# A change to a kernel

A Trainium2 kernel in raw Bass. Each change is traced through the code before it is run; then its result is given, and at the end why.

## The inputs

The reference program's inputs, by name, type and shape:

~~~text
L0_attn_x: float32 [8, 1024, 256]
L0_attn_Wa: float32 [256, 16]
L0_attn_ba: float32 [16]
L0_attn_We: float32 [256, 16]
L0_attn_be: float32 [16]
L0_attn_Wi: float32 [256, 256]
L0_attn_Wo: float32 [256, 256]
L0_attn_Wv: float32 [256, 256]
L0_attn_Wout: float32 [256, 256]
L0_attn_chi: float32 [16]
L0_attn_beta_p: float32 [16]
L0_attn_iv_p: float32 [16]
L0_attn_ov_p: float32 [16]
L0_ffn_wqkv: float32 [2, 256, 1536]
L0_ffn_q_scale: float32 [2, 64]
L0_ffn_k_scale: float32 [2, 64]
L0_ffn_wo: float32 [2, 512, 256]
L0_ffn_ln_g: float32 [2, 256]
L0_ffn_ln_b: float32 [2, 256]
L0_ffn_w1: float32 [2, 256, 1364]
L0_ffn_b1: float32 [2, 1364]
L0_ffn_w2: float32 [2, 682, 256]
L0_ffn_b2: float32 [2, 256]
L0_c: float32 [8, 256]
L0_wmod: float32 [256, 1536]
~~~

## The kernel

This version passes the check below. Parts that the changes do not touch are left out, as marked.

~~~python
from contextlib import ExitStack
import numpy as np
import concourse.bass as bass
from concourse import mybir
F32 = mybir.dt.float32
BF16 = mybir.dt.bfloat16
ALU = mybir.AluOpType
ACT = mybir.ActivationFunctionType
AX = mybir.AxisListType
P = 128
B, T, D = 8, 1024, 256
NT = T // P
DC = D // P
# ... lines 14 to 28 left out
NEXT = -(-(NU * MU - AHEAD) // 4)
CV_BANKS = (4, 5, 0, 1)
STATS = 4 * NT + 6
# ... lines 32 to 37 stand in the diff
FC = -(-HID // P)
FR = HID - (FC - 1) * P
LN_EPS = 1e-5
MASKED = -1e25
FREE = 1
SET_SILU, SET_ANGLE, SET_MOD, SET_ALL, ID_ALL = 3, 7, 23, 37, 7
def build(nc, x, Wa, ba, We, be, Wi, Wo, Wv, Wout, Wout_sw, head_vec, sgn, wqkv, q_scale, k_scale,
          wo, ln_g, ln_b, w1, b1, w2, b2, c, wmod, rope, mask, out):
    mod_d = nc.dram_tensor("mod_d", (B, 6 * D), F32, kind="Internal").ap()
    tab_d = nc.dram_tensor("tab_d", (NT, P, LAYERS * 4 * LD), F32, kind="Internal").ap()
    x1_d = nc.dram_tensor("x1_d", (B, T, D), F32, kind="Internal").ap()
    parts_d = nc.dram_tensor("parts_d", (2, PART, D, T), BF16, kind="Internal").ap()
    ctx = ExitStack()
    with ctx:
# ... lines 52 to 63 left out
        wqkv_sb = res("wqkv_sb", [P, LAYERS, DC, 3 * INNER])
        wo_sb = res("wo_sb", [P, LAYERS, INNER // P, D])
        w1_sb = res("w1_sb", [P, LAYERS, DC, 2 * HID])
        w2_sb = res("w2_sb", [P, LAYERS, FC, D])
        b1_sb = res("b1_sb", [P, LAYERS, 2, FC])
# ... lines 69 to 73 left out
        with ExitStack() as scope_a:
            tmp = nested(scope_a)
            modA = tmp("modA", [P, 3, D])
# ... lines 77 to 81 left out
            with ExitStack() as scope:
                tmp = nested(scope)
                wmod_sb = tmp("wmod_sb", [P, DC, 6 * D])
                cT = tmp("cT", [P, DC, B])
                ce = tmp("ce", [P, DC, B])
                modsb = tmp("modsb", [B, 6 * D])
                sg = tmp("sg", [B, 2, D])
# ... lines 89 to 94 left out
                scl = tmp("scl", [P, LAYERS, 4, LD])
                tabs = tmp("tabs", [P, NT, LAYERS, 4, LD])
# ... lines 97 to 111 left out
            den = tmp("den", [P, NT // NH, G])
        vt, cvT = hn, hT
        with ExitStack() as scope:
# ... lines 115 to 121 stand in the diff
                mask=tmp(f"mask_s{s}", [P, 2 * P]),
                x1n=tmp(f"x1n_s{s}", [P, 6]),
                uT=tmp(f"uT_s{s}", [P, LAYERS, 2 * P + 4]),
                big=tmp(f"big_s{s}", [P, LH, 2 * P]),
                pT=tmp(f"pT_s{s}", [P, LH, 2, P]),
                qz=tmp(f"qz_s{s}", [P, LH, P]),
                kT=tmp(f"kT_s{s}", [P, LAYERS, LH // 2, 2 * P]),
                v=tmp(f"v_s{s}", [P, LAYERS, 2, INNER]),
                oT=tmp(f"oT_s{s}", [P, INNER // P, P]),
                ush=tmp(f"ush_s{s}", [P, P]),
                crow=tmp(f"crow_s{s}", [1, LAYERS, P]),
# ... lines 133 to 145 left out
            ) | {"bk": 4 * s} for s in range(2)]
        psum = ctx.enter_context(nc.psum_tensor("psum", [P, 8, HALF], F32))
# ... lines 148 to 155 left out
        s_set_out = sem("s_set_out")
        s_x_in = sem("s_x_in")
        s_mod_in = sem("s_mod_in")
# ... lines 159 to 194 left out
        s_xs0_in = sem("s_xs0_in")
        s_xs_in = sem("s_xs_in")
        s_tab_in = sem("s_tab_in")
        s_zero = sem("s_zero")
        for s in range(2):
            S[s].update({"s_" + n: sem(f"s{s}_{n}") for n in (
                "mask_in ln0_ag ln0_rs ln0 uT_ps carry uT qkv sq vev ssum "
                "rn rope kn qkT_ps qz kT s_ps sm exp rz pn pT_ps pT o_ps oT kvprev "
                "wo_ps u1 sh_ps sh ub ln_ag ln_rs hl hl_ps hlT g_ps gelu act w2_ps u2 "
                "oo out").split()})
        X, Y = S
        def half(l, it, do, prev=True):
            before = (1 - l, it - 1 if l == 0 else it)
            for step in ("Xw2 Ys2 XuT Ys3 Xq01 Yp Xq2a Ywoa Ywob Xt Ysh Xq2b Xs0 Xs1 Xs2 Yh Xs3 Yw1a Yw1b "
                         "Xp | Yw2 Xwoa YuT Xwob Yq0a Xsh Yq0b Yq2a Xh Yq2b Xw1a Yt Xw1b Ys0 Ys1").split():
                if step == "|":
                    prev, before = True, (l, it)
                elif step[0] == "X":
# ... lines 213 to 218 stand in the diff
                tile(next(tiles))
            for q in range(AHEAD):
# ... lines 221 to 228 left out
        def _(sp):
# ... lines 230 to 235 left out
            def x_load(dst, b):
                return sp.dma_start(dst[:].unsqueeze(1), x.rearrange("b (t p) d -> p b t d", p=P)[:, bass.ds(b, 1)])
            x_load(hn, 0).then_inc(s_x_in, 16)
            with nc.allow_non_contiguous_dma("small set-up vectors"):
# ... lines 240 to 247 left out
                for l in range(LAYERS):
                    for n, v in ((0, q_scale), (1, k_scale)):
                        load(scl[:, l, n, :], v[l].partition_broadcast(P))
                        load(scl[:, l, 2 + n, 0:LD // 2], v[l, LD // 2:LD].partition_broadcast(P))
                        load(scl[:, l, 2 + n, LD // 2:LD], v[l, 0:LD // 2].partition_broadcast(P))
                load(wi_sb[:, 0], Wi.rearrange("(k p) n -> p k n", p=P))
                load(wi_sb[:, 1], Wo.rearrange("(k p) n -> p k n", p=P))
                load(wvea[:, :, 0:D], Wv.rearrange("(k p) n -> p k n", p=P))
                load(wvea[:, :, D:D + H], We.rearrange("(k p) n -> p k n", p=P))
# ... lines 257 to 265 stand in the diff
                sp.dma_start(tab_d.rearrange("t p (l n) -> l p t n", l=LAYERS)[l],
# ... lines 267 to 276 stand in the diff
                modulation(b)
                sp.wait_ge(s_vg, b * (2 * NG))
                sp.nop(nofuse=True)
                x_load(hn, b).then_inc(s_x_in, 16)
            def split_out(b):
# ... lines 282 to 287 left out
                for k in range(4):
                    sp.wait_ge(s_parts_out[k], FREE + b * 32 + 32)
                    sp.nop(nofuse=True)
            def stacks(b, g, prev=True):
# ... lines 292 to 297 left out
                for qk, order in ((0, PAIRS_Q), (1, PAIRS_K)):
                    for s, part in enumerate(order):
# ... lines 300 to 316 left out
            def x1_out(b):
                sp.wait_ge(s_x1, FREE + b * NT + NT)
                sp.nop(nofuse=True)
                sp.dma_start(x1_d.rearrange("b (t p) d -> p b t d", p=P)[:, bass.ds(b, 1)], xr[:].unsqueeze(1)).then_inc(s_x1_out, 16)
            def batch(b, more):
                for u in range(1, NU):
# ... lines 323 to 325 left out
                    if u == NU - 4 and more:
                        next_x(b + 1)
                if more:
                    split_out(b + 1)
                    stacks(b + 1, 0)
                    stacks(b + 1, 1)
                    maxima_in(b + 1, 0)
# ... lines 333 to 339 stand in the diff
                stacks(0, g, prev=False)
            maxima_in(0, 0)
            with nc.allow_non_contiguous_dma("small set-up vectors"):
                for l in range(LAYERS):
# ... lines 344 to 348 left out
                    for n in range(2):
                        o = n * HID
                        load_f(b1_sb[:, l, n, 0:FC - 1], b1[l, o:o + (FC - 1) * P].rearrange("(k p) -> p k", p=P))
                        load_f(b1_sb[0:FR, l, n, FC - 1:FC], b1[l, o + (FC - 1) * P:o + HID].unsqueeze(1))
                    load_f(b2_sb[:, l], b2[l].partition_broadcast(P))
                    load_f(lnv[:, l, 0], ln_g[l].rearrange("(k p) -> p k", p=P))
                    load_f(lnv[:, l, 1], ln_b[l].rearrange("(k p) -> p k", p=P))
            with sp.Fori(0, B - 1) as b:
                batch(b, True)
# ... lines 358 to 407 stand in the diff
        @block.tensor
        def _(pe):
# ... lines 410 to 412 left out
            for n in range(3):
                for k in range(DC):
                    mm = pe.matmul(psum[0:B, n, :], cT[:, k, :], wmod_sb[:, k, n * HALF:(n + 1) * HALF],
# ... lines 416 to 471 left out
            def st(b, e, pair):
                u, kc = e // NT, e % NT
                if kc == 0 and pair == 0:
                    pe.wait_ge(s_m_in[u % 2], FREE + b * (48 * NG) + 48 * (u // 2 + 1))
                if 2 * e + pair >= 2:
                    pe.wait_ge(s_exp, b * (NU * 16) + (2 * e + pair - 1))
# ... lines 478 to 504 left out
            def out_tile(b, t):
# ... lines 506 to 509 left out
                if t >= 2:
                    pe.wait_ge(s_x1, FREE + b * NT + t - 1)
# ... lines 512 to 515 left out
            def start(b, last=None):
                interleave(lambda q: score_job(b, q), lambda t: last is not None and out_tile(last, t),
                           lambda: maxima(b, 0))
                if last is not None:
                    pe.wait_ge(s_x1, FREE + last * NT + NT)
                st(b, 0, 0)
                st(b, 0, 1)
            def batch(b, more):
                for e in range(NU * NT):
                    u, kc = e // NT, e % NT
                    jobs = range(min(AHEAD + 4 * e, NU * MU), min(AHEAD + 4 * e + 4, NU * MU))
                    ahead = e - NEXT
# ... lines 528 to 575 left out
            def w2_block(w, l, n):
                bk = w["bk"]
                hid = w["pT"][:].rearrange("p h k n -> p (h k) n")
                pe.wait_ge(w["s_act"], n * FC + FC)
                for cc in range(FC):
                    rows = P if cc < FC - 1 else FR
                    mm = pe.matmul(psum[:, bk, 0:D], hid[0:rows, cc, :], w2_sb[0:rows, l, cc, :],
                                   start=(cc == 0), stop=(cc == FC - 1))
                mm.then_inc(w["s_w2_ps"], 1)
            def blk(name, w, l, it, prev=True):
                n, bk = it * 2 + l, w["bk"]
# ... lines 587 to 589 left out
                elif name == "uT":
                    src = w["u0"] if l == 0 else w["u"]
                    if l == 0:
                        pe.wait_ge(w["s_ln0"], it * 3 + 3)
# ... lines 594 to 610 left out
                elif name == "t":
                    qk = w["big"][:].rearrange("p h n -> p (h n)")
                    pe.wait_ge(w["s_kn"], n + 1)
# ... lines 614 to 645 left out
                elif name in ("woa", "wob"):
                    if name == "woa":
                        pe.wait_ge(w["s_oT"], n + 1)
                    half_k = INNER // P // 2
                    for k in range(half_k) if name == "woa" else range(half_k, 2 * half_k):
                        mm = pe.matmul(psum[:, bk + 1, 0:D], w["oT"][:, k, :], wo_sb[:, l, k, :],
                                       start=(k == 0), stop=(k == INNER // P - 1))
                    if name == "wob":
                        mm.then_inc(w["s_wo_ps"], 1)
                elif name == "sh":
                    pe.wait_ge(w["s_u1"], n + 1)
                    pe.matmul(psum[:, bk + 2, 0:P], turned[:], w["u"][:, P:D], start=True, stop=True) \
                        .then_inc(w["s_sh_ps"], 1)
                elif name == "h":
                    pe.wait_ge(w["s_hl"], n * 2 + 2)
                    for k in range(DC):
                        mm = pe.transpose(psum[:, bk, k * P:(k + 1) * P], w["hl"][:, k * P:(k + 1) * P], ident[:])
                    mm.then_inc(w["s_hl_ps"], 1)
                elif name in ("w1a", "w1b"):
                    if name == "w1a":
                        pe.wait_ge(w["s_hlT"], n * 2 + 2)
                    for m in range(2 * FC - 2) if name == "w1a" else range(2 * FC - 2, 2 * FC):
                        cc, rows = m % FC, P if m % FC < FC - 1 else FR
                        col = (HID if m < FC else 0) + cc * P
                        for k in range(DC):
                            mm = pe.matmul(psum[0:rows, bk + 1 + m // 4, (m % 4) * P:(m % 4 + 1) * P],
                                           w1_sb[:, l, k, col:col + rows], w["hlT"][:, k, :],
                                           start=(k == 0), stop=(k == DC - 1))
                        if m % 4 == 3:
# ... lines 675 to 694 stand in the diff
            act.activation(ce[:], cT[:], ACT.Exp, scale=-1.0).then_inc(s_set_act, 1)
            act.activation(he[:, 0:3], hv[:, 0:3], ACT.Exp, scale=-1.0).then_inc(s_set_act, 1)
# ... lines 697 to 712 left out
            def batch(b, more):
                for e in range(NU * NT):
                    for pair in range(2):
                        act.wait_ge(s_st_ps, b * (NU * 16) + (2 * e + pair + 1))
                        if e >= 2:
                            act.wait_ge(s_pv, b * (NU * NT) + (e - 1))
                        act.activation(pr[:, e % 2, 2 * pair:2 * pair + 2, :], psum[:, 2 * pair:2 * pair + 2, :],
# ... lines 720 to 723 left out
                if more:
# ... lines 725 to 736 left out
            def blk(name, w, l, it):
                n, bk = it * 2 + l, w["bk"]
# ... lines 739 to 743 left out
                elif name == "V":
                    act.wait_ge(w["s_qkv"], n * 2 + 2)
                    act.wait_ge(w["s_kvprev"], FREE + it * 4)
                    act.activation(w["v"][:, l, 1, :], psum[:, bk + 2, :], ACT.Copy).then_inc(w["s_vev"], 1)
# ... lines 748 to 754 left out
                elif name == "E":
                    for h in range(LH):
                        if h % 4 == 0:
                            act.wait_ge(w["s_sm"], n * 4 + (h // 4 * 2 + 2))
# ... lines 759 to 762 left out
                elif name == "C":
# ... lines 764 to 768 left out
                    act.activation(w["oT"][:].rearrange("p a n -> p (a n)"), psum[:, bk, :], ACT.Copy) \
                        .then_inc(w["s_oT"], 1)
                elif name == "H":
                    act.wait_ge(w["s_hl_ps"], n + 1)
                    for k in range(DC):
                        act.activation(w["hlT"][:, k, :], psum[:, bk, k * P:(k + 1) * P], ACT.Identity,
                                       scale=lnv[:, l, 0, k:k + 1], bias=lnv[:, l, 1, k:k + 1]).then_inc(w["s_hlT"], 1)
                elif name == "D":
                    gl = w["pT"][:].rearrange("p h k n -> p (h k) n")
                    for cc in range(FC):
# ... lines 779 to 781 left out
                        act.activation(gl[0:rows, cc, :], psum[0:rows, bk + 1 + cc // 4, (cc % 4) * P:(cc % 4 + 1) * P],
                                       ACT.Gelu, bias=b1_sb[0:rows, l, 1, cc:cc + 1]).then_inc(w["s_gelu"], 1)
            def turn(l, it, prev=True):
                before = (1 - l, it - 1 if l == 0 else it)
                if prev:
                    blk("E", Y, *before)
                blk("A", X, l, it)
                if prev:
                    blk("C", Y, *before)
                blk("B", X, l, it)
                blk("V", X, l, it)
                blk("E", X, l, it)
                if prev:
                    blk("D", Y, *before)
                blk("C", X, l, it)
                blk("A", Y, l, it)
                blk("H", X, l, it)
                blk("V", Y, l, it)
# ... lines 800 to 815 stand in the diff
            def link(ins):
                chain[0] += 1
# ... lines 818 to 835 left out
            link(dve.tensor_tensor(cT[:], cT[:], ce[:], ALU.mult))
# ... lines 837 to 840 left out
            link(dve.tensor_scalar(hc[:, 2], he[:, 0], float(np.pi), None, ALU.mult))
            link(dve.tensor_scalar(hc[:, 3], hc[:, 2], -1.0, float(np.pi / 2), ALU.mult, ALU.add))
            assert chain[0] == SET_ANGLE
            link(dve.tensor_tensor(hc[:, 0], he[:, 1], he[:, 2], ALU.mult))
            link(dve.tensor_tensor(hc[:, 0], hc[:, 0], he[:, 3], ALU.mult))
# ... lines 846 to 874 left out
            def split_block(b, n):
                c0, ps = b * (4 * BLOCKS), psum[:, 6 + n % 2, :]
                dve.wait_ge(s_proj, b * BLOCKS + n + 1)
                dve.wait_ge(s_parts_out[n % 4], FREE + b * 32 + 16 * (n // 4))
# ... lines 879 to 893 left out
            def gates(b):
# ... lines 895 to 898 left out
                dve.tensor_scalar(zt[:, :, H:NEA], zt[:, :, H:NEA], 1e-8, None, ALU.mult).then_inc(s_gate, 1)
            def maximum(b, q):
                u, m, kh = q // MU, (q % MU) // NH, q % NH
                dve.wait_ge(s_s_ps, b * (NU * MU) + (q + 1))
                dve.tensor_reduce(mx[:, u % 2, m, kh:kh + 1], psum[:, 6 + kh, :], AX.X, ALU.max).then_inc(s_max, 1)
# ... lines 904 to 917 left out
            def rows(b, u):
                dve.wait_ge(s_mT_ps, b * NU + u + 1)
                dve.wait_ge(s_m_in[u % 2], FREE + b * (48 * NG) + 48 * (u // 2))
                dve.tensor_copy(mrow[:, u % 2, :], bank_bf16(4 + u % 2)[0:PART * TU, 0:P]).then_inc(s_mrow, 1)
            def normalise(b, u):
# ... lines 923 to 928 left out
                dve.tensor_tensor(den[:], ov[:, :, :, DH + 1], zt[:, t0:t0 + nt, H + G * g:H + G * (g + 1)], ALU.mult).then_inc(s_den, 1)
# ... lines 930 to 948 left out
            def batch(b, more):
                for e in range(NU * NT):
# ... lines 951 to 961 left out
                    if more:
# ... lines 963 to 973 left out
                if more:
# ... lines 975 to 979 left out
                if more:
                    gates(b + 1)
                    start(b + 1, last=b)
# ... lines 983 to 985 left out
            dve.wait_ge(s_mod_in, 16)
            dve.wait_ge(s_ln1, LN1_ALL)
# ... lines 988 to 993 stand in the diff
                split_block(0, n)
            logits(0, False)
            gates(0)
            start(0)
            with dve.Fori(0, B - 1) as b:
                batch(b, True)
            batch(B - 1, False)
            def ln0(w, s, t, it):
                x1 = xs[:, s, bass.ds(t, 1), :].rearrange("p o d -> p (o d)")
                dve.bn_stats(w["x1n"][:], x1).then_inc(w["s_ln0_ag"], 1)
                dve.wait_ge(w["s_ln0_ag"], it * 2 + 1)
                dve.nop(nofuse=True)
                dve.bn_aggr(w["mv0"][:], w["x1n"][:]).then_inc(w["s_ln0_ag"], 1)
            def ln0_end(w, s, t, it):
                x1 = xs[:, s, bass.ds(t, 1), :].rearrange("p o d -> p (o d)")
                dve.wait_ge(w["s_ln0_rs"], it * 2 + 2)
                dve.tensor_scalar(w["u0"][:], x1, w["mv0"][:, 0:1], w["rs0"][:], ALU.subtract, ALU.mult).then_inc(w["s_ln0"], 1)
                dve.wait_ge(w["s_ln0"], it * 3 + 1)
                dve.tensor_tensor(w["u0"][:], w["u0"][:], modF[:, s, 1], ALU.mult).then_inc(w["s_ln0"], 1)
                dve.wait_ge(w["s_ln0"], it * 3 + 2)
                dve.tensor_tensor(w["u0"][:], w["u0"][:], modF[:, s, 0], ALU.add).then_inc(w["s_ln0"], 1)
            def finish_layer(w, l, n):
                dve.wait_ge(w["s_w2_ps"], n + 1)
                dve.wait_ge(w["s_ub"], n + 1)
                dve.tensor_tensor(w["u"][:], psum[:, w["bk"], 0:D], w["u"][:], ALU.add).then_inc(w["s_u2"], 1)
            def finish(w, s, t, it):
# ... lines 1020 to 1029 stand in the diff
                    if prev:
                        finish_layer(w, 1 - l, n - 1)
# ... lines 1032 to 1038 stand in the diff
                elif name == "A2":
                    sq = w["pT"][:].rearrange("p h k n -> p (h k n)")[:, 0:2 * INNER].rearrange("p (h d) -> p h d", d=LD)
                    qk = psum[:, bk:bk + 2, :].rearrange("p a (h d) -> p a h d", d=LD)
                    rot = flat[:, 0:2 * INNER].rearrange("p (a h d) -> p a h d", a=2, d=LD)
                    rs = flat[:, 2 * INNER:4 * INNER].rearrange("p (a h d) -> p a h d", a=2, d=LD)
                    dve.wait_ge(s_tab_in, it * 16 + 16)
                    dve.wait_ge(w["s_sq"], n + 1)
                    dve.tensor_reduce(w["ss"][:], sq, AX.X, ALU.add).then_inc(w["s_ssum"], 1)
                    dve.tensor_tensor(rot, qk, tab[:, l, 0:2].unsqueeze(2).broadcast_to([P, 2, LH, LD]), ALU.mult) \
                        .then_inc(w["s_rope"], 1)
                    hd = LD // 2
                    for lo, hi in ((0, hd), (hd, 0)):
                        ins = dve.tensor_tensor(rs[:, :, :, lo:lo + hd], qk[:, :, :, hi:hi + hd],
                                                tab[:, l, 2:4, lo:lo + hd].unsqueeze(2).broadcast_to([P, 2, LH, hd]), ALU.mult)
# ... lines 1053 to 1058 left out
                    dve.tensor_tensor(rot[:, 1], rot[:, 1], w["rn"][:, LH:2 * LH].unsqueeze(2).broadcast_to([P, LH, LD]), ALU.mult) \
                        .then_inc(w["s_kn"], 1)
                elif name == "B1":
                    dve.wait_ge(w["s_qkT_ps"], n * 2 + 2)
                    dve.wait_ge(w["s_kvprev"], FREE + it * 4)
                    dve.tensor_copy(w["kT"][:, l, :, P:2 * P], psum[:, bk + 1, :].rearrange("p (m q) -> p m q", q=P)) \
                        .then_inc(w["s_kT"], 1)
                elif name in ("B2", "B2a", "B2b", "B2c"):
                    if name == "B2":
                        dve.wait_ge(w["s_mask_in"], it * 16 + 16)
                        dve.wait_ge(w["s_rn"], n * 4 + 4)
                    for h in {"B2": range(0, 2), "B2a": range(2, 4), "B2b": range(4, 6), "B2c": range(6, 8)}[name]:
# ... lines 1071 to 1073 left out
                        ins = dve.tensor_tensor_reduce(out=w["big"][:, h, :],
                                                       in0=psum[:, bk + h // 2, (h % 2) * 2 * P:(h % 2 + 1) * 2 * P],
                                                       in1=w["mask"][:], scale=w["rn"][:, h:h + 1], scalar=-3.4e38,
                                                       op0=ALU.add, op1=ALU.max, accum_out=w["mx"][:, h:h + 1])
                    if name in ("B2a", "B2c"):
                        a = 0 if name == "B2a" else 4
                        ins.then_inc(w["s_sm"], 1)
                        dve.wait_ge(w["s_sm"], n * 4 + (a // 2 + 1))
                        dve.tensor_scalar(w["mx"][:, a:a + 4], w["mx"][:, a:a + 4], -1.0, None, ALU.mult).then_inc(w["s_sm"], 1)
                elif name == "B3":
                    for m in range(4):
# ... lines 1085 to 1087 left out
                        for h in (2 * m, 2 * m + 1):
                            ins = dve.tensor_scalar(w["big"][:, h, :], w["big"][:, h, :], w["rz"][:, h:h + 1], None, ALU.mult)
                        ins.then_inc(w["s_pn"], 1)
                elif name == "C1":
                    dve.wait_ge(w["s_wo_ps"], n + 1)
                    dve.tensor_tensor(w["u"][:], psum[:, bk + 1, 0:D], (w["u0"] if l == 0 else w["u"])[:], ALU.add) \
                        .then_inc(w["s_u1"], 1)
                elif name == "C2":
                    dve.wait_ge(w["s_u1"], n + 1)
                    dve.bn_stats(w["st"][:, 0, :], w["u"][:, 0:P]).then_inc(w["s_ln_ag"], 1)
# ... lines 1098 to 1104 stand in the diff
                    dve.wait_ge(w["s_ln_ag"], n * 3 + 2)
                    dve.nop(nofuse=True)
                    dve.bn_aggr(w["mv"][:], w["st"][:].rearrange("p a n -> p (a n)")).then_inc(w["s_ln_ag"], 1)
                elif name == "C3":
                    dve.wait_ge(w["s_ln_rs"], n * 2 + 2)
                    for k, src in ((0, w["u"][:, 0:P]), (1, w["ush"][:])):
                        dve.tensor_scalar(w["hl"][:, k * P:(k + 1) * P], src, w["mv"][:, 0:1], w["rs"][:], ALU.subtract, ALU.mult) \
                            .then_inc(w["s_hl"], 1)
                elif name == "D1":
                    dve.wait_ge(w["s_hl_ps"], n + 1)
                    for k in range(DC):
                        dve.tensor_scalar(w["hlT"][:, k, :], psum[:, bk, k * P:(k + 1) * P], lnv[:, l, 0, k:k + 1],
                                          lnv[:, l, 1, k:k + 1], ALU.mult, ALU.add).then_inc(w["s_hlT"], 1)
                elif name == "D2":
# ... lines 1119 to 1123 left out
                    for cc in range(FC):
                        rows, m = (P if cc < FC - 1 else FR), FC + cc
                        dve.scalar_tensor_tensor(out=gl[0:rows, cc, :],
                                                 in0=psum[0:rows, bk + 1 + m // 4, (m % 4) * P:(m % 4 + 1) * P],
# ... lines 1128 to 1203 stand in the diff
                gp.sem_inc(s, FREE)
            gp.memset(ident[:], 0.0).then_inc(s_id, 1)
            gp.wait_ge(s_id, 1)
# ... lines 1207 to 1213 left out
            for n, base in enumerate((1, 1 - P)):
# ... lines 1215 to 1221 left out
            def norm(b):
# ... lines 1223 to 1225 left out
                gp.tensor_scalar(rs1[:], mv1[:, :, 1], LN_EPS, 1.0, ALU.add, ALU.mult).then_inc(s_ln1, 1)
# ... lines 1227 to 1231 left out
                for t in range(NT):
                    gp.tensor_scalar(hn[:, t, :], hn[:, t, :], mv1[:, t, 0:1], rs1[:, t:t + 1], ALU.subtract, ALU.mult) \
# ... lines 1234 to 1236 left out
            gp.wait_ge(s_set_out, 16 * (1 + LAYERS))
# ... lines 1238 to 1248 left out
            def modulate(b):
                gp.wait_ge(s_mod_in, b * 16 + 16)
                gp.wait_ge(s_ln1, b * LN1_ALL + LN1_ALL)
                gp.nop(nofuse=True)
                gp.tensor_tensor(hn[:], hn[:], modA[:, 1].unsqueeze(1).broadcast_to([P, NT, D]), ALU.mult).then_inc(s_hn, 1)
                gp.wait_ge(s_hn, b * 2 + 1)
                gp.nop(nofuse=True)
                gp.tensor_tensor(hn[:], hn[:], modA[:, 0].unsqueeze(1).broadcast_to([P, NT, D]), ALU.add).then_inc(s_hn, 1)
            def values(b, g):
# ... lines 1258 to 1265 left out
                gp.tensor_tensor(vg[:, g % 2, :, :, 0:DH], vt[:, :, G * DH * g:G * DH * (g + 1)].rearrange("p t (h i) -> p t h i", i=DH),
                                 e.unsqueeze(3).broadcast_to([P, NT, G, DH]), ALU.mult).then_inc(s_vg, 1)
                gp.tensor_copy(vg[:, g % 2, :, :, DH], e).then_inc(s_vg, 1)
            def batch(b, more):
                values(b, 0)
                values(b, 1)
                gp.wait_ge(s_x1, FREE + b * NT)
                gp.nop(nofuse=True)
                gp.tensor_tensor(wga[:], wfold[:], modA[:, 2].unsqueeze(1).broadcast_to([P, DC, D]), ALU.mult).then_inc(s_wga, 1)
                values(b, 2)
                values(b, 3)
                if more:
                    norm(b + 1)
                    modulate(b + 1)
            with gp.Fori(0, B - 1) as b:
                batch(b, True)
            batch(B - 1, False)
            def ln0(w, it):
                gp.wait_ge(w["s_ln0_ag"], it * 2 + 2)
                gp.nop(nofuse=True)
                gp.tensor_scalar(w["rs0"][:], w["mv0"][:, 1:2], LN_EPS, 1.0, ALU.add, ALU.mult).then_inc(w["s_ln0_rs"], 1)
# ... lines 1287 to 1293 stand in the diff
                    gp.nop(nofuse=True)
                    gp.tensor_scalar(w["ss"][:], w["ss"][:], 1e-24, None, ALU.max).then_inc(w["s_rn"], 1)
                    for half_h in (slice(LH, 2 * LH), slice(0, LH)):
                        gp.wait_ge(w["s_rn"], n * 4 + 1)
                        gp.nop(nofuse=True)
                        gp.tensor_tensor(w["rn"][:, half_h], w["ss"][:, half_h], neghalf[:, 0:LH], ALU.pow).then_inc(w["s_rn"], 1)
                    gp.wait_ge(w["s_rn"], n * 4 + 3)
                    gp.nop(nofuse=True)
                    gp.tensor_scalar(w["rn"][:, 0:LH], w["rn"][:, 0:LH], 8.0, 1.0, ALU.mult, ALU.mult).then_inc(w["s_rn"], 1)
# ... lines 1303 to 1308 stand in the diff
                    gp.wait_ge(w["s_ln_ag"], n * 3 + 3)
                    gp.nop(nofuse=True)
                    gp.tensor_scalar(w["rs"][:], w["mv"][:, 1:2], LN_EPS, 1.0, ALU.add, ALU.mult).then_inc(w["s_ln_rs"], 1)
# ... lines 1312 to 1358 stand in the diff
    inv = (n(1.0) / n(10000.0) ** (half / n(LD))).astype(n)
    t = np.arange(T, dtype=n)
    fr = t[:, None] * inv[None, :]
    fr = np.concatenate([fr, fr], -1)
    base = (half + n(0.4 * LD)) / n(1.4 * LD)
# ... lines 1364 to 1371 left out
    mask = np.stack([keep & ((k >= 0) | (w > 0)) for w in range(NT)])
    return rope, np.where(mask, 0.0, MASKED).astype(n)
def kernel(**inputs):
# ... lines 1375 to 1377 left out
    rope, mask = _constants()
# ... lines 1379 to 1399 left out
~~~

## The check

Each version is built for the chip and then run in the instruction-level simulator with its race detector on. The run must end, and the outputs must be finite and agree with the reference within bounds. A version can fail by a data race, a semaphore race, a deadlock, NaN or inf, wrong values, a read of memory that it has not written, or a refusal by the build. The simulator fills memory that was never written with NaN and refuses most reads of bytes that still belong to an earlier tile.

## Change 1, to the kernel above

~~~diff
--- before.py
+++ after.py
@@ -32,6 +32,7 @@
 STACK_IN = 16 * 2 * len(PAIRS_Q)
 VW = 32
 NEA = 2 * H
+PAIRS = B // 2
 LAYERS, LH, LD = 2, 8, 64
 INNER = LH * LD
 HID = 682
@@ -115,7 +116,9 @@
             tmp = nested(scope)
             tab = tmp("tab", [P, LAYERS, 4, LD])
             xs = tmp("xs", [P, 2, NT, D])
-            modF = tmp("modF", [P, 2, 3, D])
+            modF = tmp("modF", [P, 2, 2, D])
+            zero = tmp("zero", [P, P])
+            gateF = tmp("gateF", [P, 2, D])
             S = [dict(
                 u0=tmp(f"u0_s{s}", [P, D]),
                 u=tmp(f"u_s{s}", [P, D]),
@@ -213,6 +216,18 @@
                     do(step[1:], X, l, it)
                 elif prev:
                     do(step[1:], Y, *before)
+        def windows(eng, step):
+            def pair(i, more):
+                with eng.Fori(1, NT - 1) as t:
+                    step(i, t, i * NT + t)
+                step(i, NT - 1, i * NT + (NT - 1))
+                if more:
+                    step(i + 1, 0, i * NT + NT)
+            with eng.Fori(0, PAIRS - 1) as i:
+                pair(i, True)
+            pair(PAIRS - 1, False)
+        def is_window(t, n):
+            return isinstance(t, int) and t == n
         def interleave(score, tile, rows, behind=0):
             tiles = iter(range(NT))
             for _ in range(5):
@@ -257,9 +272,16 @@
                 load(wvea[:, :, D + H:D + NEA], Wa.rearrange("(k p) n -> p k n", p=P))
                 load(bias_ea[:, 0:H], be.partition_broadcast(P))
                 load(bias_ea[:, H:NEA], ba.partition_broadcast(P))
+            md = mod_d.rearrange("b n -> (b n)")
+            def modulation(b):
+                sp.dma_start(modA[:].rearrange("p a d -> p (a d)"),
+                             md[bass.ds(b * (6 * D), 3 * D)].partition_broadcast(P)).then_inc(s_mod_in, 16)
             sp.wait_ge(s_set_dve, SET_MOD)
             sp.nop(nofuse=True)
             sp.dma_start(mod_d, modsb[:]).then_inc(s_set_out, 16)
+            sp.wait_ge(s_set_out, 16)
+            sp.nop(nofuse=True)
+            modulation(0)
             sp.wait_ge(s_set_dve, SET_ALL)
             sp.nop(nofuse=True)
             for l in range(LAYERS):
@@ -267,10 +289,6 @@
                              tabs[:, :, l].rearrange("p t a d -> p t (a d)")).then_inc(s_set_out, 16)
             sp.wait_ge(s_set_out, 16 * (1 + LAYERS))
             sp.nop(nofuse=True)
-            md = mod_d.rearrange("b n -> (b n)")
-            def modulation(b):
-                sp.dma_start(modA[:].rearrange("p a d -> p (a d)"),
-                             md[bass.ds(b * (6 * D), 3 * D)].partition_broadcast(P)).then_inc(s_mod_in, 16)
             def next_x(b):
                 sp.wait_ge(s_wga, b)
                 sp.nop(nofuse=True)
@@ -333,7 +351,6 @@
                 x1_out(b)
                 if more:
                     x_in(b + 1)
-            modulation(0)
             x_in(0, prev=False)
             split_out(0)
             for g in range(2):
@@ -358,50 +375,54 @@
             batch(B - 1, False)
             sp.wait_ge(s_x1_out, B * 16)
             sp.nop(nofuse=True)
-            with sp.Fori(0, B // 2) as i:
-                for w in S:
-                    sp.wait_ge(w["s_out"], FREE + i * (16 * NT))
+            def pair_in(i, last):
+                done, lo, hi = (s_xs_in, NT - 1, NT) if last else (s_xs0_in, 0, NT - 1)
+                for s in range(2):
+                    if last:
+                        sp.dma_start(gateF[:, s], md[bass.ds(i * (12 * D) + (6 * s + 5) * D, D)].partition_broadcast(P)) \
+                            .then_inc(done, 16)
+                    else:
+                        sp.dma_start(modF[:, s].rearrange("p a d -> p (a d)"),
+                                     md[bass.ds(i * (12 * D) + (6 * s + 3) * D, 2 * D)].partition_broadcast(P)).then_inc(done, 16)
+                    sp.dma_start(xs[:, s, lo:hi].unsqueeze(1),
+                                 x1_d.rearrange("b (t p) d -> p b t d", p=P)[:, bass.ds(i * 2 + s, 1), lo:hi]).then_inc(done, 16)
+            def tables(t, it, wait):
+                if wait:
+                    for w in S:
+                        sp.wait_ge(w["s_kn"], it * 2)
+                        sp.nop(nofuse=True)
+                sp.dma_start(tab[:].rearrange("p l a d -> p (l a d)"),
+                             tab_d[bass.ds(t, 1)].rearrange("o p n -> p (o n)")).then_inc(s_tab_in, 16)
+            def masks(w, t, it, wait):
+                if wait:
+                    sp.wait_ge(w["s_sm"], it * 8)
                     sp.nop(nofuse=True)
-                for s in range(2):
-                    sp.dma_start(modF[:, s].rearrange("p a d -> p (a d)"),
-                                 md[bass.ds(i * (12 * D) + (6 * s + 3) * D, 3 * D)].partition_broadcast(P)).then_inc(s_xs0_in, 16)
-                for lo, hi, done in ((0, 1, s_xs0_in), (1, NT, s_xs_in)):
-                    for s in range(2):
-                        sp.dma_start(xs[:, s, lo:hi].unsqueeze(1),
-                                     x1_d.rearrange("b (t p) d -> p b t d", p=P)[:, bass.ds(i * 2 + s, 1), lo:hi]).then_inc(done, 16)
-                sp.wait_ge(s_zero, i * 8 + 10)
+                sp.dma_start(w["mask"][:], mask[bass.ds(t, 1)].rearrange("o p n -> p (o n)")).then_inc(w["s_mask_in"], 16)
+            def store(w, s, i, t, it):
+                sp.wait_ge(w["s_oo"], it * 2 + 2)
                 sp.nop(nofuse=True)
-                def tables(t, it, wait):
-                    if wait:
-                        for w in S:
-                            sp.wait_ge(w["s_kn"], it * 2)
-                            sp.nop(nofuse=True)
-                    sp.dma_start(tab[:].rearrange("p l a d -> p (l a d)"),
-                                 tab_d[bass.ds(t, 1)].rearrange("o p n -> p (o n)")).then_inc(s_tab_in, 16)
-                def masks(w, t, it, wait):
-                    if wait:
-                        sp.wait_ge(w["s_sm"], it * 8)
+                sp.dma_start(out.rearrange("(i j) (t p) d -> i j t p d", j=2, p=P)[bass.ds(i, 1), s, bass.ds(t, 1)]
+                             .rearrange("o q p d -> p (o q d)"), w["o"][:]).then_inc(w["s_out"], 16)
+            def window(i, t, it, prev=True):
+                before = (i - 1, NT - 1) if is_window(t, 0) else (i, t - 1)
+                tables(t, it, prev)
+                for s, w in enumerate(S):
+                    masks(w, t, it, prev)
+                    if prev:
+                        store(w, s, *before, it - 1)
+                if is_window(t, NT - 1) and not isinstance(i, int):
+                    for w in S:
+                        sp.wait_ge(w["s_ln0"], it * 3 + 3)
                         sp.nop(nofuse=True)
-                    sp.dma_start(w["mask"][:], mask[bass.ds(t, 1)].rearrange("o p n -> p (o n)")).then_inc(w["s_mask_in"], 16)
-                def store(w, s, t, it):
-                    sp.wait_ge(w["s_oo"], it * 2 + 2)
-                    sp.nop(nofuse=True)
-                    sp.dma_start(out.rearrange("(i j) (t p) d -> i j t p d", j=2, p=P)[bass.ds(i, 1), s, bass.ds(t, 1)]
-                                 .rearrange("o q p d -> p (o q d)"), w["o"][:]).then_inc(w["s_out"], 16)
-                def window(t, it, prev):
-                    tables(t, it, prev)
-                    masks(X, t, it, prev)
-                    if prev:
-                        store(X, 0, t - 1, it - 1)
-                    masks(Y, t, it, prev)
-                    if prev:
-                        store(Y, 1, t - 1, it - 1)
-                window(0, i * NT, False)
-                with sp.Fori(1, NT) as t:
-                    window(t, i * NT + t, True)
-                last = i * NT + (NT - 1)
-                store(X, 0, NT - 1, last)
-                store(Y, 1, NT - 1, last)
+                    pair_in(i + 1, False)
+                if is_window(t, 0) and prev:
+                    pair_in(i, True)
+            pair_in(0, False)
+            pair_in(0, True)
+            window(0, 0, 0, prev=False)
+            windows(sp, window)
+            for s, w in enumerate(S):
+                store(w, s, PAIRS - 1, NT - 1, PAIRS * NT - 1)
             for w in S:
                 sp.wait_ge(w["s_out"], FREE + 16 * (B // 2) * NT)
                 sp.nop(nofuse=True)
@@ -675,20 +696,18 @@
                             mm.then_inc(w["s_g_ps"], 1)
                 else:
                     raise ValueError(name)
-            def first(name, w, l, it):
-                blk(name, w, l, it, prev=l == 1)
             pe.wait_ge(s_wf, 16 * loads[1])
-            with pe.Fori(0, B // 2) as i:
-                half(0, i * NT, first, prev=False)
-                half(1, i * NT, first)
-                with pe.Fori(1, NT) as t:
-                    for l in range(LAYERS):
-                        half(l, i * NT + t, blk)
-                last = i * NT + (NT - 1)
-                w2_block(X, 1, last * 2 + 1)
-                for name in ("s2", "s3", "p", "woa", "wob", "sh", "h", "w1a", "w1b"):
-                    blk(name, Y, 1, last)
-                w2_block(Y, 1, last * 2 + 1)
+            half(0, 0, lambda name, w, l, it: blk(name, w, l, it, prev=l == 1), prev=False)
+            half(1, 0, blk)
+            def window(i, t, it):
+                for l in range(LAYERS):
+                    half(l, it, blk)
+            windows(pe, window)
+            last = PAIRS * NT - 1
+            w2_block(X, 1, last * 2 + 1)
+            for name in ("s2", "s3", "p", "woa", "wob", "sh", "h", "w1a", "w1b"):
+                blk(name, Y, 1, last)
+            w2_block(Y, 1, last * 2 + 1)
         @block.scalar
         def _(act):
             act.wait_ge(s_wts, 16 * loads[0])
@@ -800,16 +819,15 @@
                 blk("D", X, l, it)
                 blk("B", Y, l, it)
             act.wait_ge(s_wf, 16 * loads[1])
-            with act.Fori(0, B // 2) as i:
-                act.wait_ge(s_zero, i * 8 + 10)
-                turn(0, i * NT, prev=False)
-                turn(1, i * NT)
-                with act.Fori(1, NT) as t:
-                    for l in range(LAYERS):
-                        turn(l, i * NT + t)
-                last = i * NT + (NT - 1)
-                for name in "ECD":
-                    blk(name, Y, 1, last)
+            act.wait_ge(s_zero, 7)
+            turn(0, 0, prev=False)
+            turn(1, 0)
+            def window(i, t, it):
+                for l in range(LAYERS):
+                    turn(l, it)
+            windows(act, window)
+            for name in "ECD":
+                blk(name, Y, 1, PAIRS * NT - 1)
         @block.vector
         def _(dve):
             chain = [0]
@@ -988,6 +1006,7 @@
             dve.tensor_tensor(hn[:], hn[:], modA[:, 1].unsqueeze(1).broadcast_to([P, NT, D]), ALU.mult).then_inc(s_hn, 1)
             dve.wait_ge(s_hn, 1)
             dve.tensor_tensor(hn[:], hn[:], modA[:, 0].unsqueeze(1).broadcast_to([P, NT, D]), ALU.add).then_inc(s_hn, 1)
+            dve.wait_ge(s_set_out, 16 * (1 + LAYERS))
             for c in range(4):
                 take_hT(0, c)
             for n in range(BLOCKS):
@@ -1020,10 +1039,10 @@
                 x1 = xs[:, s, bass.ds(t, 1), :].rearrange("p o d -> p (o d)")
                 dve.wait_ge(w["s_u2"], it * 2 + 2)
                 dve.wait_ge(w["s_out"], FREE + it * 16)
-                dve.tensor_tensor(w["o"][:], w["u"][:], modF[:, s, 2], ALU.mult).then_inc(w["s_oo"], 1)
+                dve.tensor_tensor(w["o"][:], w["u"][:], gateF[:, s], ALU.mult).then_inc(w["s_oo"], 1)
                 dve.wait_ge(w["s_oo"], it * 2 + 1)
                 dve.tensor_tensor(w["o"][:], w["o"][:], x1, ALU.add).then_inc(w["s_oo"], 1)
-            def blk(name, w, l, it, prev=True):
+            def blk(name, w, l, t, it, prev=True):
                 n, bk = it * 2 + l, w["bk"]
                 flat = w["big"][:].rearrange("p h n -> p (h n)")
                 if name == "F":
@@ -1032,7 +1051,8 @@
                 elif name == "U":
                     uT = w["uT"][:, l]
                     dve.wait_ge(w["s_uT_ps"], n + 1)
-                    dve.tensor_copy(uT[:, P + 1:P + 2], uT[:, 2 * P + 1:2 * P + 2]).then_inc(w["s_carry"], 1)
+                    dve.tensor_copy(uT[:, P + 1:P + 2], zero[:, 0:1] if is_window(t, 0) else uT[:, 2 * P + 1:2 * P + 2]) \
+                        .then_inc(w["s_carry"], 1)
                     dve.wait_ge(w["s_carry"], n + 1)
                     dve.tensor_copy(uT[:, 0:2 * (P + 2)].rearrange("p (a n) -> p a n", a=2)[:, :, 0:P],
                                     psum[:, bk, 0:D].rearrange("p (a n) -> p a n", a=2)).then_inc(w["s_uT"], 1)
@@ -1098,7 +1118,7 @@
                     dve.wait_ge(w["s_sh_ps"], n + 1)
                     dve.tensor_copy(w["ush"][:], psum[:, bk + 2, 0:P]).then_inc(w["s_sh"], 1)
                     dve.wait_ge(w["s_sh"], n * 3 + 1)
-                    dve.tensor_copy(w["ush"][0:1, :], w["crow"][:, l]).then_inc(w["s_sh"], 1)
+                    dve.tensor_copy(w["ush"][0:1, :], zero[0:1, :] if is_window(t, 0) else w["crow"][:, l]).then_inc(w["s_sh"], 1)
                     dve.wait_ge(w["s_sh"], n * 3 + 2)
                     dve.tensor_copy(w["crow"][:, l], psum[0:1, bk + 2, 0:P]).then_inc(w["s_sh"], 1)
                     dve.bn_stats(w["st"][:, 1, :], w["ush"][:]).then_inc(w["s_ln_ag"], 1)
@@ -1128,76 +1148,80 @@
                                                  scalar=b1_sb[0:rows, l, 0, cc:cc + 1], in1=gl[0:rows, cc, :],
                                                  op0=ALU.add, op1=ALU.mult).then_inc(w["s_act"], 1)
             def turn(l, t, it, prev=True, ahead=True):
-                before = (1 - l, it - 1 if l == 0 else it)
-                blk("F", X, l, it, prev)
-                blk("U", X, l, it)
+                t_before = NT - 1 if is_window(t, 0) else t - 1
+                before = (0, t, it) if l == 1 else (1, t_before, it - 1)
+                t_next = 0 if is_window(t, NT - 1) else t + 1
+                blk("F", X, l, t, it, prev)
+                blk("U", X, l, t, it)
                 if prev:
                     blk("B2b", Y, *before)
                     blk("B2c", Y, *before)
                     if l == 0:
-                        finish(X, 0, t - 1, it - 1)
+                        finish(X, 0, t_before, it - 1)
                     blk("B3", Y, *before)
-                blk("A2", X, l, it)
+                blk("A2", X, l, t, it)
                 if prev:
                     blk("C1", Y, *before)
-                blk("B1", X, l, it)
+                blk("B1", X, l, t, it)
                 if prev:
                     blk("C2", Y, *before)
-                blk("B2", X, l, it)
+                blk("B2", X, l, t, it)
                 if prev:
                     blk("C3", Y, *before)
-                blk("B2a", X, l, it)
+                blk("B2a", X, l, t, it)
                 if prev:
                     blk("D1", Y, *before)
-                blk("B2b", X, l, it)
-                blk("B2c", X, l, it)
-                blk("B3", X, l, it)
+                blk("B2b", X, l, t, it)
+                blk("B2c", X, l, t, it)
+                blk("B3", X, l, t, it)
                 if prev:
                     blk("D2", Y, *before)
                 if l == 1 and ahead:
                     for s in range(2):
-                        ln0(S[s], s, t + 1, it + 1)
-                blk("F", Y, l, it, prev)
-                blk("U", Y, l, it)
-                blk("C1", X, l, it)
-                blk("C2", X, l, it)
-                blk("C3", X, l, it)
-                blk("A2", Y, l, it)
+                        ln0(S[s], s, t_next, it + 1)
+                blk("F", Y, l, t, it, prev)
+                blk("U", Y, l, t, it)
+                blk("C1", X, l, t, it)
+                blk("C2", X, l, t, it)
+                blk("C3", X, l, t, it)
+                blk("A2", Y, l, t, it)
                 if prev and l == 0:
-                    finish(Y, 1, t - 1, it - 1)
-                blk("B1", Y, l, it)
-                blk("D2", X, l, it)
-                blk("B2", Y, l, it)
-                blk("B2a", Y, l, it)
+                    finish(Y, 1, t_before, it - 1)
+                blk("B1", Y, l, t, it)
+                blk("D2", X, l, t, it)
+                blk("B2", Y, l, t, it)
+                blk("B2a", Y, l, t, it)
                 if l == 1 and ahead:
                     for s in range(2):
-                        ln0_end(S[s], s, t + 1, it + 1)
+                        ln0_end(S[s], s, t_next, it + 1)
             dve.wait_ge(s_wf, 16 * loads[1])
-            dve.nop(nofuse=True)
-            with dve.Fori(0, B // 2) as i:
-                dve.wait_ge(s_zero, i * 8 + 10)
-                dve.wait_ge(s_xs0_in, i * 64 + 64)
-                for s in range(2):
-                    ln0(S[s], s, 0, i * NT)
-                for s in range(2):
-                    ln0_end(S[s], s, 0, i * NT)
-                turn(0, 0, i * NT, prev=False)
-                dve.wait_ge(s_xs_in, i * 32 + 32)
-                turn(1, 0, i * NT)
-                with dve.Fori(1, NT - 1) as t:
-                    for l in range(LAYERS):
-                        turn(l, t, i * NT + t)
-                last = i * NT + (NT - 1)
-                for l in range(LAYERS):
-                    turn(l, NT - 1, last, ahead=False)
-                finish_layer(X, 1, last * 2 + 1)
-                for name in ("B2b", "B2c"):
-                    blk(name, Y, 1, last)
-                finish(X, 0, NT - 1, last)
-                for name in ("B3", "C1", "C2", "C3", "D1", "D2"):
-                    blk(name, Y, 1, last)
-                finish_layer(Y, 1, last * 2 + 1)
-                finish(Y, 1, NT - 1, last)
+            dve.wait_ge(s_zero, 7)
+            dve.wait_ge(s_xs0_in, 64)
+            for s in range(2):
+                ln0(S[s], s, 0, 0)
+            for s in range(2):
+                ln0_end(S[s], s, 0, 0)
+            turn(0, 0, 0, prev=False)
+            turn(1, 0, 0)
+            dve.wait_ge(s_xs_in, 64)
+            def window(i, t, it):
+                ahead = not (is_window(t, NT - 1) and isinstance(i, int))
+                turn(0, t, it)
+                if is_window(t, NT - 1) and ahead:
+                    dve.wait_ge(s_xs0_in, i * 64 + 128)
+                turn(1, t, it, ahead=ahead)
+                if is_window(t, 0):
+                    dve.wait_ge(s_xs_in, i * 64 + 64)
+            windows(dve, window)
+            t, last = NT - 1, PAIRS * NT - 1
+            finish_layer(X, 1, last * 2 + 1)
+            for name in ("B2b", "B2c"):
+                blk(name, Y, 1, t, last)
+            finish(X, 0, t, last)
+            for name in ("B3", "C1", "C2", "C3", "D1", "D2"):
+                blk(name, Y, 1, t, last)
+            finish_layer(Y, 1, last * 2 + 1)
+            finish(Y, 1, t, last)
         @block.gpsimd
         def _(gp):
             for s in (s_x1, *s_parts_out, *s_m_in, *(w[n] for w in S for n in ("s_out", "s_kvprev"))):
@@ -1287,7 +1311,7 @@
                 gp.wait_ge(w["s_ln0_rs"], it * 2 + 1)
                 gp.nop(nofuse=True)
                 gp.tensor_tensor(w["rs0"][:], w["rs0"][:], neghalf[:, 0:1], ALU.pow).then_inc(w["s_ln0_rs"], 1)
-            def blk(name, w, l, it):
+            def blk(name, w, l, t, it):
                 n = it * 2 + l
                 if name == "A":
                     gp.wait_ge(w["s_ssum"], n + 1)
@@ -1303,6 +1327,10 @@
                 elif name == "C":
                     gp.wait_ge(w["s_o_ps"], n + 1)
                     gp.nop(nofuse=True)
+                    if is_window(t, NT - 1):
+                        gp.memset(w["v"][:, l, 0, :], 0.0).then_inc(w["s_kvprev"], 1)
+                        gp.memset(w["kT"][:, l, :, 0:P], 0.0).then_inc(w["s_kvprev"], 1)
+                        return
                     gp.tensor_copy(w["v"][:, l, 0, :], w["v"][:, l, 1, :]).then_inc(w["s_kvprev"], 1)
                     gp.tensor_copy(w["kT"][:, l, :, 0:P], w["kT"][:, l, :, P:2 * P]).then_inc(w["s_kvprev"], 1)
                 elif name == "D":
@@ -1312,47 +1340,35 @@
                     gp.wait_ge(w["s_ln_rs"], n * 2 + 1)
                     gp.nop(nofuse=True)
                     gp.tensor_tensor(w["rs"][:], w["rs"][:], neghalf[:, 0:1], ALU.pow).then_inc(w["s_ln_rs"], 1)
-            def turn(l, it, prev=True, ahead=True):
-                before = (1 - l, it - 1 if l == 0 else it)
-                blk("A", X, l, it)
+            def turn(l, t, it, prev=True, ahead=True):
+                before = (0, t, it) if l == 1 else (1, NT - 1 if is_window(t, 0) else t - 1, it - 1)
+                blk("A", X, l, t, it)
                 if prev:
                     blk("D", Y, *before)
                     blk("C", Y, *before)
                 if l == 1 and ahead:
                     for w in S:
                         ln0(w, it + 1)
-                blk("D", X, l, it)
-                blk("A", Y, l, it)
-                blk("C", X, l, it)
+                blk("D", X, l, t, it)
+                blk("A", Y, l, t, it)
+                blk("C", X, l, t, it)
             gp.wait_ge(s_x1_out, B * 16)
             gp.nop(nofuse=True)
+            zeros = [w["qz"][:] for w in S] + [zero[:]] + [z for w in S for z in (w["kT"][:, :, :, 0:P], w["v"][:, :, 0, :])]
+            for n, buf in enumerate(zeros):
+                gp.memset(buf, 0.0).then_inc(s_zero, 1)
+                gp.wait_ge(s_zero, n + 1)
+                gp.nop(nofuse=True)
             for w in S:
-                gp.memset(w["qz"][:], 0.0).then_inc(s_zero, 1)
-            gp.wait_ge(s_zero, 2)
-            gp.nop(nofuse=True)
-            with gp.Fori(0, B // 2) as i:
-                for w in S:
-                    gp.wait_ge(w["s_out"], FREE + i * (16 * NT))
-                    gp.nop(nofuse=True)
-                for s in range(2):
-                    w = S[s]
-                    for k, buf in enumerate((w["uT"][:, :, 2 * P + 1:2 * P + 2], w["kT"][:, :, :, 0:P], w["v"][:, :, 0, :],
-                                             w["crow"][:])):
-                        gp.memset(buf, 0.0).then_inc(s_zero, 1)
-                        gp.wait_ge(s_zero, i * 8 + (2 + 4 * s + k + 1))
-                        gp.nop(nofuse=True)
-                for w in S:
-                    ln0(w, i * NT)
-                turn(0, i * NT, prev=False)
-                turn(1, i * NT)
-                with gp.Fori(1, NT - 1) as t:
-                    for l in range(LAYERS):
-                        turn(l, i * NT + t)
-                last = i * NT + (NT - 1)
-                for l in range(LAYERS):
-                    turn(l, last, ahead=False)
-                for name in "DC":
-                    blk(name, Y, 1, last)
+                ln0(w, 0)
+            turn(0, 0, 0, prev=False)
+            turn(1, 0, 0)
+            def window(i, t, it):
+                turn(0, t, it)
+                turn(1, t, it, ahead=not (is_window(t, NT - 1) and isinstance(i, int)))
+            windows(gp, window)
+            for name in "DC":
+                blk(name, Y, 1, NT - 1, PAIRS * NT - 1)
 def _constants():
     n = np.float32
     half = np.arange(0, LD, 2, dtype=n)
~~~

### Trace

1. The diff, hunk by hunk.
- `PAIRS = B // 2` = 4.
- `modF` shrinks to `[P, 2, 2, D]`. `zero` `[P, P]` and `gateF` `[P, 2, D]` are new.
- `windows` runs `Fori(1, NT - 1)` (t = 1..6), then int t = 7, then int t = 0 of the next pair. `is_window` is true only for a Python int.
- `modulation(0)` moves ahead of the table stores.
- SP: `pair_in`, `window` and `store` are pipelined across pairs, using `s_xs0_in`, `s_xs_in` and `s_out`.
- PE and ACT: per-pair prologues and epilogues go. ACT waits `s_zero` 7.
- DVE: adds a `s_set_out` wait; `finish` uses `gateF`; `U` and `C2` take `zero` when `is_window(t, 0)`; `turn` carries t.
- Pool: seven memsets once; `C` clears `v` and `kT` at window 7; the per-pair memsets of `uT`, `kT`, `v` and `crow` go.

2. Space: `modF` 6144 to 4096 bytes, `gateF` +2048, `zero` +512. Net growth is 512 bytes; the total cannot be formed from what is printed.

3. Is `modA` filled from a landed `mod_d`? SP waits `s_set_out` 16 before `modulation(0)`, and only the `mod_d` store has been issued by then. One DMA gives 16, so that is the full count. DVE formerly learned of the table stores through `s_mod_in`; the new `dve.wait_ge(s_set_out, 16 * (1 + LAYERS))` stands before `take_hT`, and Pool keeps its own. ACT's part of the set-up is left out, so nothing is concluded there.

4. `s_zero`: 2 `qz` + 1 `zero` + 2 × (`kT`, `v`) = 7. ACT and DVE both wait 7. The list holds no `crow` and no `uT` column.

5. Input counts. `pair_in(0, False)` issues 2 × 2 DMAs, 64 on `s_xs0_in`; `pair_in(0, True)` gives 64 on `s_xs_in`. DVE waits 64 and, after `turn(1, 0, 0)`, 64. In that turn `ln0` reads `xs[:, s, 1]`, which is in the 0..6 part, so it has landed. At window 7 of pair 0 DVE waits 128 = two pairs. At window 0 of pair 1 it waits `1 * 64 + 64` = 128 on `s_xs_in`. All are full totals.

6. Can the prefetch overwrite live data? At window 7 (it = 7) SP has waited `s_oo` for window 6 on both streams, so `finish` is done with tiles 0..6. It then waits `s_ln0` 7·3+3 = 24, the last read of `modF` for window 7. Tile 7 and `gateF` are untouched until `pair_in(i, True)` in the next window 0, after both `store` waits on `s_oo` for window 7. The ordering closes.

7. Deadlock? SP at window 7 needs `s_ln0` 24, produced in `turn(1, 6, 6)`. DVE's 128 wait comes between `turn(0, 7, 7)` and `turn(1, 7, 7)`. SP needs `finish` of window 6, which lies in `turn(0, 7, 7)`, before that wait. At window 0 SP's `tables` wait `s_kn` it·2, produced by the preceding window's `A2`. X's `finish` precedes Y's, matching the stores. No cycle. The last window has int i = 3, so `ahead` is False on DVE and Pool alike.

8. `s_kvprev` on Pool: each `C` gives 2 whether it copies or clears, so 4 per window and stream, matching `FREE + it * 4`. For Y, `before` at int t = 0 is `(1, NT - 1, it - 1)`, so layer 1 of window 7 does clear. At t = 7, `t - 1` is 6, a copy. In the loop `t - 1` is 0..5, all copies, correct. The clear follows `s_o_ps`, as the copy did.

9. The `uT` carry. `blk("U", X, l, t, it)` and `blk("U", Y, l, t, it)` both run under the window's own t. For window 0 that is int 0 in `turn(0, 0, 0)`, `turn(1, 0, 0)` and `step(i + 1, 0, ...)`. Both layers of both streams take `zero`; the removed memset of the column is covered.

10. Is the same true for `C2`, whose Y part is delayed by one turn? Four cases of window 0 of pair 0:
- X, layer 0: `turn(0, 0, 0)`, int 0, `zero`.
- X, layer 1: `turn(1, 0, 0)`, int 0, `zero`.
- Y, layer 0: in `turn(1, 0, 0)`, `before = (0, t, it)`, int 0, `zero`.
- Y, layer 1: in the next `turn(0, t, it)`, `before = (1, t_before, it - 1)`.

That last turn is the first trip of `with eng.Fori(1, NT - 1) as t`. There t is the loop's runtime value, and `t_before = ... else t - 1` is an expression on it. Its value is 0, yet `isinstance(t, int) and t == n` is false. One instruction serves all six trips, so it cannot be special for t = 1.

11. So `dve.tensor_copy(w["ush"][0:1, :], zero[0:1, :] if is_window(t, 0) else w["crow"][:, l])` reads `crow[:, 1]` of Y, at DVE it = 1, `before` it = 0, n = 1. Who wrote it? The writer is `dve.tensor_copy(w["crow"][:, l], psum[0:1, bk + 2, 0:P])`, which stands after the read in the same block. Y's layer-0 `C2` wrote `crow[:, 0]` only. The former `memset` of `w["crow"][:]` is gone and step 4 shows no replacement. Nothing printed writes Y's `crow[:, 1]` first.

12. The consequence. Those 512 bytes were either never written (NaN) or hold what a tensor of the closed scope left. They become row 0 of `ush`, feed `bn_stats`, `hl` and then the MLP of Y's first token. In pairs 1 to 3 the same instruction takes the last row of the preceding pair's window 7, a finite wrong value where zero is due. Whether phase one covered those bytes depends on allocations left out.

13. The same question for X: all its `C2` calls use their own t. Window 7's Y part at int t = 0 has `t_before` 7 and correctly reads `crow`. The epilogue passes t = 7. Only the Y, layer 1, window 0 case is lost.

14. Weighing. Ordering and counts hold in the places traced. The forecast fault is certain on every schedule: the first trip of the window loop reads Y's `crow[:, 1]` before any write under that name. It is met before the finite error of later pairs. It should show as a read of unwritten or left-over memory; NaN in the output, or plainly wrong values if old bytes are finite, are the next likeliest forms.

Verdict before the run: it reads memory that it has not written, or goes out of bounds (chance of passing: 4 in 100).

### Result

The version read memory that it had not written, or went out of bounds.

~~~text
RuntimeError: Attempt to read data for sbuf tensor crow_s1 (id: 99) accessed memory that's uninitialized
~~~

## Trying a fix

Step 11 found this: `crow_s1` in the message is Y's `crow`, read by the delayed layer-1 `C2` of window 0, where `t - 1` is no int. A repair can zero `crow` once beforehand and again at window 7, always an int, covering later pairs too.

~~~diff
--- before.py
+++ after.py
@@ -820,5 +820,5 @@
                 blk("B", Y, l, it)
             act.wait_ge(s_wf, 16 * loads[1])
-            act.wait_ge(s_zero, 7)
+            act.wait_ge(s_zero, 9)
             turn(0, 0, prev=False)
             turn(1, 0)
@@ -1121,5 +1121,6 @@
                     dve.tensor_copy(w["ush"][0:1, :], zero[0:1, :] if is_window(t, 0) else w["crow"][:, l]).then_inc(w["s_sh"], 1)
                     dve.wait_ge(w["s_sh"], n * 3 + 2)
-                    dve.tensor_copy(w["crow"][:, l], psum[0:1, bk + 2, 0:P]).then_inc(w["s_sh"], 1)
+                    dve.tensor_copy(w["crow"][:, l], zero[0:1, :] if is_window(t, NT - 1) else psum[0:1, bk + 2, 0:P]) \
+                        .then_inc(w["s_sh"], 1)
                     dve.bn_stats(w["st"][:, 1, :], w["ush"][:]).then_inc(w["s_ln_ag"], 1)
                     dve.wait_ge(w["s_ln_ag"], n * 3 + 2)
@@ -1196,5 +1197,5 @@
                         ln0_end(S[s], s, t_next, it + 1)
             dve.wait_ge(s_wf, 16 * loads[1])
-            dve.wait_ge(s_zero, 7)
+            dve.wait_ge(s_zero, 9)
             dve.wait_ge(s_xs0_in, 64)
             for s in range(2):
@@ -1355,5 +1356,6 @@
             gp.wait_ge(s_x1_out, B * 16)
             gp.nop(nofuse=True)
-            zeros = [w["qz"][:] for w in S] + [zero[:]] + [z for w in S for z in (w["kT"][:, :, :, 0:P], w["v"][:, :, 0, :])]
+            zeros = [w["qz"][:] for w in S] + [zero[:]] + [w["crow"][:] for w in S] + \
+                [z for w in S for z in (w["kT"][:, :, :, 0:P], w["v"][:, :, 0, :])]
             for n, buf in enumerate(zeros):
                 gp.memset(buf, 0.0).then_inc(s_zero, 1)
~~~

Both `crow` tensors are cleared before DVE passes `s_zero`, now 9 = 2 + 1 + 2 + 4. Window 7 leaves zero for the delayed read of the next pair, and `s_sh` still rises by three per block. No buffer is added, so space stays the same. The remaining risk is an ordering fault in the new prefetch across pairs that the early stop hid; the printed counts close, which makes a pass likely. Chance of passing: 87 in 100.

The patched version passed the check.

The run confirms that zeroing `crow` once and again at window 7 lets the check pass; the version was not run on a chip. The patch cures the fault and gives up no overlap or part of the change. No run tested the window 7 write apart from the first memsets. The branch to `zero` in the read of `crow` is now redundant, since `crow` is zero at every window 0.

## Why change 1 failed

The rule comes from the code: `is_window` needs `isinstance(t, int) and t == n`, so a runtime expression whose value is 0 fails it when the instruction is built. Before the change, the per-pair memset of `w["crow"][:]` protected the read whatever index the delayed block carried.

A chip would be harmed: the bytes in pair 0 are undefined, and pairs 1 to 3 would take the preceding pair's last row where zero is due (not run).

The trace in hindsight. The forecast was right, and steps 10 and 11 decided it. The result settles the doubt of steps 12 and 14: the bytes counted as uninitialized, not as finite leftovers. The second fault of step 12, the stale row in pairs 1 to 3, is absent from the patched version, since window 7 now writes `zero` into `crow`. Steps 2 and 3 left the space total and ACT's set-up open because of left-out lines; the patched version keeps both, so in the simulator neither fails.

To carry over. When a per-iteration reset becomes a build-time test on the loop index, trace every block issued one turn late. Its index may be a runtime expression in the loop's first trip, so the test misses that window and the removed memset is no longer covered.
